# A change to a kernel

A Trainium2 kernel in Tile. Each change is traced through the code before it is run; then its result is given, and at the end why.

## The inputs

From the reference program:

~~~python
kernel_name = 'mk_xattn_ffn_d2_seqx_r8_df4a0a'
~~~

The reference program's inputs, by name, type and shape:

~~~text
x: float32 [64, 64, 128]
ctx_768: float32 [64, 64, 96]
mask_BxS_bf1: bool [64, 64]
mask_BxS2_bf1: bool [64, 64]
L0_xattn_Wq: float32 [128, 128]
L0_xattn_Wk: float32 [96, 128]
L0_xattn_Wv: float32 [96, 128]
L0_xattn_W_film_in: float32 [128, 256]
L0_xattn_b_film_in: float32 [256]
L0_xattn_W_film_out: float32 [128, 256]
L0_xattn_b_film_out: float32 [256]
L0_xattn_g_norm_in: float32 [128]
L0_xattn_b_norm_in: float32 [128]
L0_xattn_g_norm_out: float32 [128]
L0_xattn_b_norm_out: float32 [128]
L0_xattn_g_ffn: float32 [128]
L0_xattn_b_ffn: float32 [128]
L0_xattn_W1: float32 [128, 512]
L0_xattn_b1: float32 [512]
L0_xattn_W2: float32 [512, 128]
L0_xattn_b2: float32 [128]
L0_xattn_log_dt: float32 [128]
L0_xattn_A_re: float32 [128, 64]
L0_xattn_A_im: float32 [128, 64]
L0_xattn_C_re: float32 [128, 64]
L0_xattn_C_im: float32 [128, 64]
L0_xattn_D_skip: float32 [128]
L0_xattn_mod_gate: float32 []
L0_ffn_rw1: float32 [128, 512]
L0_ffn_rb1: float32 [512]
L0_ffn_rw2: float32 [512, 8]
L0_ffn_rb2: float32 [8]
L0_ffn_ew1: float32 [8, 128, 512]
L0_ffn_eb1: float32 [8, 512]
L0_ffn_ew2: float32 [8, 512, 128]
L0_ffn_eb2: float32 [8, 128]
L1_xattn_Wq: float32 [128, 128]
L1_xattn_bq: float32 [128]
L1_xattn_Wk: float32 [96, 128]
L1_xattn_bk: float32 [128]
L1_xattn_Wv: float32 [96, 128]
L1_xattn_bv: float32 [128]
L1_xattn_Wo: float32 [128, 128]
L1_xattn_bo: float32 [128]
L1_xattn_scale: float32 [1]
L1_ffn_Wg: float32 [8, 128]
L1_ffn_W1: float32 [8, 256, 128]
L1_ffn_b1: float32 [8, 256]
L1_ffn_A1: float32 [8, 16, 128]
L1_ffn_B1: float32 [8, 256, 16]
L1_ffn_W2: float32 [8, 128, 256]
L1_ffn_b2: float32 [8, 128]
L1_ffn_A2: float32 [8, 16, 256]
L1_ffn_B2: float32 [8, 128, 16]
L1_ffn_W3: float32 [8, 256, 128]
L1_ffn_b3: float32 [8, 256]
L1_ffn_A3: float32 [8, 16, 128]
L1_ffn_B3: float32 [8, 256, 16]
~~~

## The kernel

This version passes the check below. Parts that the changes do not touch are left out, as marked.

~~~python
import math
from contextlib import ExitStack
import numpy as np
import concourse.bass as bass
import concourse.tile as tile
from concourse import mybir
from concourse._compat import with_exitstack
# ... lines 8 to 13 stand in the diff
ALU = mybir.AluOpType
AX = mybir.AxisListType
PSUM = bass.MemoryType.PSUM
DRAM = bass.MemoryType.DRAM
P = 128
NT = 32
NG = 8
GT = 4
EPS = 1e-5
TAKEN = -3.0e38
MASKED = -1.0e30
# ... lines 25 to 30 stand in the diff
    ("log_dt", 1), ("D_skip", 1), ("g_ffn", 1), ("b_ffn", 1), ("b1", 4), ("rb1", 4),
    ("bq", 1), ("bk", 1), ("bv", 1), ("eb1", 32), ("lb1", 16), ("lb3", 16),
    ("A_re", 64), ("A_im", 64), ("C_re", 64), ("C_im", 64),
):
    PV[_n] = (_at, _w)
    _at += _w
NPV = _at
RV = {}
# ... lines 39 to 45 stand in the diff
NRV = _at
def bc(ap, axis, n):
    a = ap.unsqueeze(axis)
    shape = list(a.shape)
    shape[axis] = n
    return a.to_broadcast(shape)
def pipelined(stages, beside=()):
    todo, live, beside = list(stages), [], list(beside)
    end = object()
    while todo or live:
        if todo:
            live.append(todo.pop(0))
        live = [s for s in live if next(s, end) is not end]
        beside = [s for s in beside if next(s, end) is not end]
    for s in beside:
        for _ in s:
            pass
@with_exitstack
def fused_kernel(ctx: ExitStack, tc: tile.TileContext, d, out):
    nc = tc.nc
    V, A, G, T = nc.vector, nc.scalar, nc.gpsimd, nc.tensor
    cst = ctx.enter_context(tc.tile_pool(name="cst", bufs=1))
    wk = ctx.enter_context(tc.tile_pool(name="wk", bufs=2))
    sm = ctx.enter_context(tc.tile_pool(name="sm", bufs=3))
    pst = ctx.enter_context(tc.tile_pool(name="pst", bufs=2, space=PSUM))
    psm = ctx.enter_context(tc.tile_pool(name="psm", bufs=4, space=PSUM))
    pss = ctx.enter_context(tc.tile_pool(name="pss", bufs=2, space=PSUM))
    dram = ctx.enter_context(tc.tile_pool(name="dram", bufs=1, space=DRAM))
    def pt():
        return pst.tile([P, 512], F32, tag="t", name="pt")
    def pm():
        return psm.tile([P, 512], F32, tag="m", name="pm")
    def ps():
        return pss.tile([P, 512], F32, tag="s", name="ps")
    def w4(tag, **kw):
        return wk.tile([P, GT, P], F32, tag=tag, name=tag, **kw)
    x_v = d["x"].rearrange("(n p) c -> p n c", p=P)
    ctx_v = d["ctx"].rearrange("(n p) c -> p n c", p=P)
    out_v = out.rearrange("(n p) c -> p n c", p=P)
    X = []
    for g in range(NG):
        X.append(cst.tile([P, GT, P], F32, tag=f"X{g}", name=f"X{g}"))
    ctxT = [cst.tile([96, 512], F32, tag=f"ctxT{g}", name=f"ctxT{g}") for g in range(NG)]
    nc.sync.dma_start(X[0], x_v[:, 0:GT, :])
    pv = cst.tile([P, NPV], F32, name="pv")
    nc.sync.dma_start(pv, d["pv"])
    rv = cst.tile([P, NRV], F32, name="rv")
    nc.scalar.dma_start(rv, d["rv"].to_broadcast([P, NRV]))
    def col(name, i=0):
        a, _ = PV[name]
        return pv[:, a + i : a + i + 1]
    def cols(name):
        a, w = PV[name]
        return pv[:, a : a + w]
    def row(name):
        a, w = RV[name]
        return rv[:, a : a + w]
    def load(name, shape, src, eng=nc.sync):
        t = cst.tile(shape, F32, tag=name, name=name)
        eng.dma_start(t, src)
        return t
    Wq0 = load("Wq0", [P, P], d["Wq0"])
    Wk0 = load("Wk0", [96, P], d["Wk0"])
    Wv0 = load("Wv0", [96, P], d["Wv0"])
    WF = load("WF", [P, 512], d["WF"])
    vm8 = cst.tile([P, NT, 64], U8, name="vm8")
    for b2 in range(2):
        nc.scalar.dma_start(
            vm8[64 * b2 : 64 * b2 + 64],
            bc(d["vmask"].rearrange("(n two) g -> two n g", two=2)[b2], 0, 64),
        )
    tm8 = cst.tile([P, NT], U8, name="tm8")
    nc.scalar.dma_start(tm8, d["tmask"])
    W1 = load("W1", [P, 512], d["W1"])
    W2 = load("W2", [P, 4, P], d["W2"].rearrange("(c p) e -> p c e", p=P))
    rw1 = load("rw1", [P, 512], d["rw1"])
    rw2 = load("rw2", [P, 4, E8], d["rw2"].rearrange("p (c e) -> p c e", e=E8))
    Wq1 = load("Wq1", [P, P], d["Wq1"])
    Wk1 = load("Wk1", [96, P], d["Wk1"])
# ... lines 125 to 131 stand in the diff
    G.memset(ones, 1.0)
    mhalf = cst.tile([P, GT], F32, name="mhalf")
    G.memset(mhalf, -0.5)
    tri = cst.tile([P, P], F32, name="tri")
    G.affine_select(
        out=tri, in_=ones, compare_op=ALU.is_gt, fill=0.0, base=0, pattern=[[1, P]], channel_multiplier=-1
    )
    I2 = cst.tile([P, 64], F32, name="I2")
    V.tensor_tensor(I2, ident[:, 0:64], ident[:, 64:128], ALU.add)
    def block_mask(name, width, n):
        m = cst.tile([P, n], F32, tag=name, name=name)
        G.affine_select(
            out=m, in_=ones[:, 0:n], compare_op=ALU.is_ge, fill=0.0, base=0,
            pattern=[[-width, n]], channel_multiplier=1,
        )
        G.affine_select(
            out=m, in_=m, compare_op=ALU.is_ge, fill=0.0, base=width - 1,
            pattern=[[width, n]], channel_multiplier=-1,
        )
        return m
    m32 = block_mask("m32", 32, 4)
    m64 = block_mask("m64", 64, 2)
    m8 = block_mask("m8", 8, 16)
    mh = cst.tile([P, 4], F32, name="mh")
# ... lines 156 to 161 stand in the diff
    mg = row("mod_gate")
    V.tensor_scalar(WF, WF, mg, None, ALU.mult)
    fb = cst.tile([P, 512], F32, name="fb")
    V.tensor_scalar(fb[:, 0:256], row("bf_in"), mg, None, ALU.mult)
# ... lines 166 to 178 stand in the diff
            V.bn_stats(st[:, j, :], src[:, j, :])
        mv = keep if keep is not None else sm.tile([P, GT, 2], F32, tag="mv", name="mv")
        for j in range(GT):
            V.bn_aggr(mv[:, j, :], st[:, j, :])
        ve = sm.tile([P, GT], F32, tag="ve", name="ve")
        G.tensor_scalar(ve, mv[:, :, 1], EPS, None, ALU.add)
        G.tensor_tensor(mv[:, :, 1], ve, mhalf, ALU.pow)
        return mv
    def ln_apply(dst, src, mv):
        for j in range(GT):
            V.tensor_scalar(dst[:, j, :], src[:, j, :], mv[:, j, 0:1], mv[:, j, 1:2], ALU.subtract, ALU.mult)
# ... lines 190 to 196 stand in the diff
    stat = [big.tile([P, GT, 2], F32, tag=f"stat{g}", name=f"stat{g}") for g in range(NG)]
    cT = [big.tile([P, 512], F32, tag=f"cT{g}", name=f"cT{g}") for g in range(NG)]
    XC = [big.tile([P, P, 16], F32, tag=f"XC{h}", name=f"XC{h}") for h in range(2)]
    BT = big.tile([P, P, 64], F32, name="BT")
    def s4d_kernel():
        bt, x1 = BT.rearrange("p d l -> p (d l)"), XC[1].rearrange("p d n -> p (d n)")
        place = {}
        def s(tag, n=64, parts=P):
            at = place.setdefault(tag, sum(-(-w // 64) * 64 for w in width.values()))
            width[tag] = n
            assert at + n <= 2048
            return x1[0:parts, at : at + n]
        width = {}
        def tt(o, a, b, op, eng=G):
            eng.tensor_tensor(o, a, b, op)
            return o
        Are, Aim, Cre, Cim = (cols(n) for n in ("A_re", "A_im", "C_re", "C_im"))
        ebase = s("ebase")
        G.memset(ebase, math.e)
        fix = 1.0 - math.log(float(np.float32(math.e)))
        def exp_to(o, x, n):
            t = s("exc", n)
            G.tensor_tensor(o, ebase[:, 0:n], x, ALU.pow)
            G.tensor_scalar(t, x, fix, 1.0, ALU.mult, ALU.add)
            G.tensor_tensor(o, o, t, ALU.mult)
        dt = s("dt", 1)
        exp_to(dt, col("log_dt"), 1)
# ... lines 224 to 228 left out
        yield
        V.reciprocal(q, q)
        V.tensor_scalar(q, q, 2.0, None, ALU.mult)
        are, th = s("are"), s("th")
        V.tensor_scalar(are, Are, dt, None, ALU.mult)
        V.tensor_scalar(th, Aim, dt, None, ALU.mult)
        er = s("er")
        exp_to(er, are, 64)
# ... lines 237 to 246 left out
        A.activation(sn, th, AF.Sin)
        A.activation(sh, th, AF.Sin, scale=0.5)
        yield
        cs = s("cs")
        tt(cs, sh, sh, ALU.mult)
        G.tensor_scalar(cs, cs, -2.0, 1.0, ALU.mult, ALU.add)
# ... lines 253 to 313 left out
        G.affine_select(
            out=flip, in_=flip, compare_op=ALU.not_equal, fill=1.0, base=-63,
            pattern=[[1, 127]], channel_multiplier=1,
# ... lines 317 to 329 left out
    wa = l0.enter_context(tc.tile_pool(name="wa", bufs=2))
    SC0 = 1.0 / float(np.sqrt(32).astype(np.float32))
    def attn0(g, pp, sh):
        if pp == 0:
# ... lines 334 to 337 left out
            mv = ln_stats(X[g], stat[g])
# ... lines 339 to 345 left out
            xT = wk.tile([P, 512], F32, tag="xT", name="xT")
# ... lines 347 to 375 left out
        mx = wa.tile([P, 8, 4, 8], F32, tag="mx", name="mx")
# ... lines 377 to 398 left out
        for b2 in range(2):
            A.activation(am2[:, :, b2, :], am, AF.Copy, scale=m64[:, b2 : b2 + 1])
        if pp == 0:
            mv = ln_stats(sh["xt"])
# ... lines 403 to 410 left out
        if pp == 0:
            sh["amT"] = wa.tile([P, 512], F32, tag="amT", name="amT")
        amT = sh["amT"]
        A.copy(amT[:, 256 * pp : 256 * pp + 256], t[:, 0:256])
        if pp == 0:
            return
        v = pm()
        for j in range(GT):
            T.matmul(v[:, j * P : (j + 1) * P], ctxT[g][:, j * P : (j + 1) * P], Wv0, start=True, stop=True)
        Vg = wa.tile([P, GT, P], F32, tag="Vg", name="Vg")
        A.copy(Vg.rearrange("p j c -> p (j c)"), v)
        c = pm()
        for j in range(GT):
            T.matmul(c[:, j * P : (j + 1) * P], Vg[:, j, :], amT[:, j * P : (j + 1) * P], start=True, stop=True)
        A.copy(cT[g], c)
        yield
# ... lines 427 to 436 left out
    def film(g, pp, which):
        f_ps = pm()
        for jj in range(2):
            j = 2 * pp + jj
            T.matmul(
# ... lines 442 to 444 left out
        f = wa.tile([P, 2, 256], F32, tag="f", name="f")
        V.tensor_tensor(
            f, f_ps.rearrange("p (j c) -> p j c", j=2), bc(fb[:, 256 * which : 256 * which + 256], 1, 2), ALU.add
        )
        return f
    def conv(h):
        for d0 in range(0, P, 32):
            for b2 in range(2):
                r = slice(64 * b2, 64 * b2 + 64)
                y = pm()
                for dd in range(32):
                    T.matmul(
                        y[r, dd * 16 : (dd + 1) * 16], BT[r, d0 + dd, :], XC[h][r, d0 + dd, :],
                        start=True, stop=True,
                    )
                A.copy(XC[h][r, d0 : d0 + 32, :].rearrange("p d n -> p (d n)"), y[r, :])
            yield
    def post0(g):
        xt = w4("xt")
        ln_apply(xt, X[g], stat[g])
        xs = w4("xl")
        n0 = (GT * g) % 16
        for pp in range(2):
            f = film(g, pp, 1)
            yv = XC[g // 4][:, :, n0 + 2 * pp : n0 + 2 * pp + 2].rearrange("p d n -> p n d")
            xp = xs[:, 2 * pp : 2 * pp + 2, :]
# ... lines 471 to 481 stand in the diff
        V.tensor_scalar(hT, t, col("g_ffn"), col("b_ffn"), ALU.mult, ALU.add)
        gl = wa.tile([P, 4, 512], F32, tag="big", name="gl")
        for c in range(4):
            h_ps = pm()
            T.matmul(h_ps, W1[:, c * P : (c + 1) * P], hT, start=True, stop=True)
            A.activation(gl[:, c, :], h_ps, AF.Gelu, bias=col("b1", c))
        yield
        o = pm()
        for j in range(GT):
            for c in range(4):
                T.matmul(
                    o[:, j * P : (j + 1) * P], gl[:, c, j * P : (j + 1) * P], W2[:, c, :],
                    start=(c == 0), stop=(c == 3),
                )
# ... lines 496 to 502 stand in the diff
        G.tensor_tensor(X[g], X[g], on, ALU.add)
    def convolutions():
        yield from s4d_kernel()
        shared[4]["free"] = True
        for h in range(2):
            while "done" not in shared[4 * h + 3]:
                yield
            yield from conv(h)
    shared = [{} for _ in range(NG)]
    pipelined(
        [attn0(g, pp, shared[g]) for g in range(NG) for pp in range(2)]
        + [iter(()), iter(())] + [post0(g) for g in range(4)],
        [convolutions()],
    )
# ... lines 517 to 548 stand in the diff
        hr = we.tile([P, 4, 512], F32, tag="h", name="hr")
        for c in range(4):
            h_ps = pm()
            T.matmul(h_ps, rw1[:, c * P : (c + 1) * P], xT, start=True, stop=True)
            A.activation(hr[:, c, :], h_ps, AF.Relu, bias=col("rb1", c))
        yield
        l_ps = ps()
        for j in range(GT):
            for c in range(4):
                T.matmul(
                    l_ps[:, j * E8 : (j + 1) * E8], hr[:, c, j * P : (j + 1) * P], rw2[:, c, :],
                    start=(c == 0), stop=(c == 3),
                )
        lg = sm.tile([P, GT, E8], F32, tag="lg", name="lg")
        V.tensor_tensor(
            lg, l_ps[:, 0 : GT * E8].rearrange("p (j e) -> p j e", e=E8), bc(row("rb2"), 1, GT), ALU.add
# ... lines 565 to 571 stand in the diff
            V.tensor_tensor(cum[:, n0 + j + 1, :], cum[:, n0 + j, :], sel[:, j, :], ALU.add)
        p_ps = ps()
        T.matmul(p_ps[:, 0 : GT * E8], tri, sel.rearrange("p j e -> p (j e)"), start=True, stop=False)
        T.matmul(
            p_ps[:, 0 : GT * E8], ones, cum[:, n0:n1, :].rearrange("p j e -> p (j e)"), start=False, stop=True
        )
        po = sm.tile([P, 2, GT, E8], F32, tag="po", name="po")
        V.tensor_tensor(
            po, oh, bc(p_ps[:, 0 : GT * E8].rearrange("p (j e) -> p j e", e=E8), 1, 2), ALU.mult
# ... lines 581 to 597 stand in the diff
        for j in range(GT):
            V.max(mx[:, j, :], lg[:, j, :])
            V.max_index(ix[:, j, :], mx[:, j, :], lg[:, j, :])
        ef = sm.tile([P, 2, GT], F32, tag="ef", name="ef")
        V.tensor_copy(ef, ix[:, :, 0:2].rearrange("p j k -> p k j"))
        oh = sm.tile([P, 2, GT, E8], F32, tag="oh", name="oh")
# ... lines 604 to 621 stand in the diff
        yield
        h = we.tile([P, 4, 512], F32, tag="h", name="h")
        for c in range(4):
            h_ps = pm()
            T.matmul(h_ps, ew1[:, e, c * P : (c + 1) * P], dT, start=True, stop=True)
            if c % 2:
                V.tensor_scalar(h[:, c, :], h_ps, col("eb1", 4 * e + c), 0.0, ALU.add, ALU.max)
            else:
                A.activation(h[:, c, :], h_ps, AF.Relu, bias=col("eb1", 4 * e + c))
        yield
        o = pm()
        for j in range(4):
            for c in range(4):
                T.matmul(
                    o[:, j * P : (j + 1) * P], h[:, c, j * P : (j + 1) * P], ew2[:, e, c, :],
                    start=(c == 0), stop=(c == 3),
# ... lines 638 to 646 stand in the diff
        V.tensor_scalar(w[:, 0, :], w[:, 1, :], 1.0, None, ALU.add)
# ... lines 648 to 705 stand in the diff
            V.tensor_tensor(wv, u, wv, ALU.add)
    vmk = w1.tile([P, 8, 2, 8], F32, name="vmk")
    for a in range(2):
        V.tensor_copy(vmk[:, :, a, :], m64[:, a : a + 1].unsqueeze(2).to_broadcast([P, 8, 8]))
    smk = w1.tile([P, 4, 2, 2], F32, name="smk")
    for a in range(2):
        V.tensor_copy(smk[:, :, a, :], m64[:, a : a + 1].unsqueeze(2).to_broadcast([P, 4, 2]))
    Vz = [w1.tile([P, 8, 16, 9], F32, tag=f"Vz{i}", name=f"Vz{i}") for i in range(2)]
    for i in range(2):
        V.tensor_copy(
            Vz[i][:, :, :, 8], bc(vmk[:, :, :, 0].rearrange("p a b -> p (a b)"), 1, 8)
# ... lines 717 to 722 stand in the diff
            G.tensor_tensor(X[g], X[g], bc(row("bo"), 1, GT), ALU.add)
            k = pm()
            T.matmul(k, Wk1, ctxT[g], start=True, stop=True)
            kb = wf.tile([P, 512], F32, tag="kb", name="kb")
            A.activation(kb, k, AF.Identity, bias=col("bk"))
            t = to_features(xn)
            xT = wk.tile([P, 512], F32, tag="xT", name="xT")
            A.copy(xT, t)
            q = pm()
            T.matmul(q, Wq1, xT, start=True, stop=True)
            qb = wf.tile([P, 512], F32, tag="qb", name="qb")
            A.activation(qb, q, AF.Identity, bias=col("bq"))
            sh["Qz"] = Qz = wf.tile([P, 8, 4, 64], F32, tag="Qz", name="Qz")
            sh["Kz"] = Kz = wf.tile([P, 8, 4, 64], F32, tag="Kz", name="Kz")
            kv, qv = kb.rearrange("p (b k) -> p b k", k=64), qb.rearrange("p (b q) -> p b q", q=64)
            for i in range(4):
                A.activation(Kz[:, :, i, :], kv, AF.Copy, scale=mh[:, i : i + 1])
            for i in range(4):
                V.tensor_scalar(Qz[:, :, i, :], qv, rms[:, i : i + 1], None, ALU.mult)
        yield
        vz = Vz[g % 2]
        if j % 2 == 0:
            v = pm()
            for b in range(4):
                for i in range(2):
                    T.matmul(
# ... lines 749 to 757 left out
        for b in (2 * j, 2 * j + 1):
            s_ps = pm()
            for rr in range(2):
                T.matmul(
# ... lines 762 to 765 left out
            mxs = sm.tile([P, 8], F32, tag="mxs", name="mxs")
            V.tensor_reduce(mxs, sv, AX.X, ALU.max)
            e = wf.tile([P, 8, 64], F32, tag="e1", name="e1", bufs=4)
            V.tensor_tensor(e, sv, bc(mxs, 2, 64), ALU.subtract)
            A.activation(e, e, AF.Exp)
            es.append(e.rearrange("p h k -> p (h k)"))
        yield
        av = pss.tile([P, 2, 144], F32, tag="s", name="av")
        for bb in range(2):
            t = pt()
            for i in range(4):
                T.transpose(t[:, i * P : (i + 1) * P], es[bb][:, i * P : (i + 1) * P], ident)
            eT = wf.tile([P, 512], F32, tag="eT", name="eT")
            A.copy(eT, t)
            vb = vz[:, 2 * j + bb].rearrange("p (rr r2 hp h2) c -> p rr hp r2 (h2 c)", rr=2, r2=2, hp=2)
            for i in range(4):
                T.matmul(
# ... lines 783 to 785 left out
        yield
        a9 = av.rearrange("p b (h c) -> p (b h) c", c=9)
        rc = sm.tile([P, 2, 16], F32, tag="rc", name="rc")
        V.reciprocal(rc.rearrange("p b h -> p (b h)"), a9[:, :, 8])
        V.tensor_tensor(rc, rc, bc(smk.rearrange("p a b c -> p (a b c)"), 1, 2), ALU.mult)
        on = wf.tile([P, 2, P], F32, tag="on", name="on")
        V.tensor_tensor(
            on.rearrange("p b (h c) -> p (b h) c", c=8), a9[:, :, 0:8],
            bc(rc.rearrange("p b h -> p (b h)"), 2, 8), ALU.mult,
        )
        yield
        o_ps = ps()
        for bb in range(2):
            T.matmul(o_ps[:, 64 * bb : 64 * bb + 64], on[:, bb, :], I2, start=True, stop=True)
        if j == 0:
            sh["oT"] = wf.tile([P, 512], F32, tag="oT", name="oT")
        oT = sh["oT"]
        A.activation(oT[:, j * P : (j + 1) * P], o_ps[:, 0:P], AF.Identity, bias=col("bv"))
        if j < GT - 1:
            return
        yield
        o = pm()
# ... lines 808 to 822 stand in the diff
        l_ps = ps()
        for j in range(GT):
# ... lines 825 to 875 stand in the diff
        "g_ffn": f(a0 + "g_ffn")[:, None], "b_ffn": f(a0 + "b_ffn")[:, None],
        "b1": chunks(f(a0 + "b1")), "rb1": chunks(f(f0 + "rb1")),
        "bq": f(a1 + "bq")[:, None], "bk": f(a1 + "bk")[:, None], "bv": f(a1 + "bv")[order][:, None],
        "eb1": chunks(f(f0 + "eb1").ravel()), "lb1": chunks(f(f1 + "b1").ravel()),
        "lb3": chunks(f(f1 + "b3").ravel()),
        "A_re": f(a0 + "A_re"), "A_im": f(a0 + "A_im"), "C_re": f(a0 + "C_re"), "C_im": f(a0 + "C_im"),
# ... lines 882 to 888 stand in the diff
    d = {
        "x": f("x").reshape(-1, P),
        "ctx": f("ctx_768").reshape(-1, 96),
        "tmask": f("mask_BxS_bf1").reshape(NT, P).T.view(np.uint8),
        "vmask": f("mask_BxS2_bf1").view(np.uint8),
        "pv": np.concatenate([vec[n] for n in PV], axis=1),
        "rv": np.concatenate([rows[n] for n in RV])[None, :],
        "Wq0": f(a0 + "Wq"), "Wk0": f(a0 + "Wk"), "Wv0": f(a0 + "Wv"),
        "WF": np.concatenate([f(a0 + "W_film_in"), f(a0 + "W_film_out")], axis=1),
# ... lines 898 to 915 stand in the diff
    import concourse.bacc as bacc
    from concourse.bass_utils import run_bass_kernel_spmd
    arrays = {f"in_{k}": v for k, v in _layout(inputs).items()}
    nc = bacc.Bacc("TRN2", target_bir_lowering=False, num_devices=1)
    d = {
        k[3:]: nc.dram_tensor(k, v.shape, mybir.dt.from_np(v.dtype), kind="ExternalInput").ap()
        for k, v in arrays.items()
    }
    out = nc.dram_tensor("out_0", (NT * P, P), F32, kind="ExternalOutput").ap()
    with tile.TileContext(nc) as tc:
        fused_kernel(tc, d, out)
    r = run_bass_kernel_spmd(nc, [arrays], core_ids=[0])
    return r.results[0]["out_0"].reshape(_SHAPE)
~~~

## The check

Each version is built for the chip and then run in the instruction-level simulator with its race detector on. The run must end, and the outputs must be finite and agree with the reference within bounds. A version can fail by a data race, a semaphore race, a deadlock, NaN or inf, wrong values, a read of memory that it has not written, or a refusal by the build. The simulator fills memory that was never written with NaN and refuses most reads of bytes that still belong to an earlier tile. Tile gives a tile its slot at its first write; tiles of one tag take their slots in the order in which the code first writes them, while other ready work may be reordered; a deadlock over slots is found when the kernel is built. The race detector takes semaphore waits and drains, with what follows from them, as order. Queue order serves between TensorE's matmuls and transposes, except in the row-tile case below; on another engine it does not order a compute instruction's write after an earlier compute instruction's read, whatever the distance. It also counts as data races, when nothing orders them, two engines on one PSUM bank and 32-partition quadrant, reads included; two matmuls from different row tiles of one tiling mode into one bank and quadrant; and two Pool instructions in which different Q7 cores both read or both write the same 16 partitions, the cores being counted from each operand's start partition. A wait on an engine's compute instruction covers its earlier compute instructions. Most reads of SBUF or PSUM bytes last written under another tensor's name are refused, padding included.

## Change 1, to the kernel above

~~~diff
--- before.py
+++ after.py
@@ -8,6 +8,7 @@
 from concourse.masks import make_identity
 F32 = mybir.dt.float32
 I32 = mybir.dt.int32
+BF16 = mybir.dt.bfloat16
 U32 = mybir.dt.uint32
 U8 = mybir.dt.uint8
 AF = mybir.ActivationFunctionType
@@ -25,6 +26,13 @@
 E8 = 8
 CAP = 512
 NSLOT = E8 * CAP
+NTOK = NT * P
+RW = 132
+DEST, WT, FLAG = P, P + 1, P + 2
+NOWHERE = 1 << 20
+REG = NTOK + P
+NT1 = 2 * NT + E8 - 1
+TB = 72
 PV = {}
 _at = 0
 for _n, _w in (
@@ -39,7 +47,7 @@
 _at = 0
 for _n, _w in (
     ("g_in", 128), ("b_in", 128), ("g_out", 128), ("b_out", 128), ("b2", 128), ("bo", 128),
-    ("eb2", 1024), ("bf_in", 256), ("bf_out", 256), ("rb2", 8), ("mod_gate", 1), ("scale", 1),
+    ("bf_in", 256), ("bf_out", 256), ("rb2", 8), ("mod_gate", 1), ("scale", 1),
 ):
     RV[_n] = (_at, _w)
     _at += _w
@@ -125,7 +133,6 @@
     Wv1 = load("Wv1", [96, P], d["Wv1"])
     Wo1 = load("Wo1", [P, P], d["Wo1"])
     WgT = load("WgT", [P, E8], d["WgT"])
-    lb2 = load("lb2", [E8, P], d["lb2"])
     ident = cst.tile([P, P], F32, name="ident")
     make_identity(nc, ident)
     ones = cst.tile([P, P], F32, name="ones")
@@ -156,6 +163,13 @@
     V.tensor_reduce(mh, m8.rearrange("p (r h) -> p h r", h=4), AX.X, ALU.add)
     iota8 = cst.tile([P, E8], F32, name="iota8")
     G.iota(iota8, pattern=[[1, E8]], base=0, channel_multiplier=0, allow_small_or_imprecise_dtypes=True)
+    tok = cst.tile([P, 2, NT], I32, name="tok")
+    G.iota(tok, pattern=[[NTOK, 2], [P, NT]], base=0, channel_multiplier=1)
+    empty = cst.tile([P, RW], F32, name="empty")
+    G.memset(empty, 0.0)
+    nowhere = cst.tile([P, 1], I32, name="nowhere")
+    G.memset(nowhere, NOWHERE)
+    V.tensor_copy(empty[:, DEST : DEST + 1].bitcast(I32), nowhere)
     tm4 = cst.tile([P, NT], F32, name="tm4")
     V.tensor_copy(tm4, tm8)
     V.tensor_scalar(tm4, tm4, 0.25, None, ALU.mult)
@@ -166,13 +180,19 @@
     V.tensor_scalar(fb[:, 256:512], row("bf_out"), mg, None, ALU.mult)
     V.tensor_scalar(fb[:, 0:128], fb[:, 0:128], 1.0, None, ALU.add)
     V.tensor_scalar(fb[:, 256:384], fb[:, 256:384], 1.0, None, ALU.add)
-    disp = dram.tile([NSLOT, P], F32, name="disp")
-    eo_d = dram.tile([NSLOT, P], F32, name="eo_d")
+    disp = dram.tile([NSLOT, RW], F32, name="disp")
+    nc.sync.dma_start(disp.rearrange("(p a) c -> p a c", p=P), bc(empty, 1, NSLOT // P))
+    Y0 = dram.tile([2 * NTOK, P], F32, name="Y0")
     zero = cst.tile([P, 512], F32, name="zero")
     G.memset(zero, 0.0)
     nc.sync.dma_start(
-        disp.rearrange("(p a b) c -> p a (b c)", p=P, b=4), bc(zero, 1, NSLOT // P // 4)
+        Y0.rearrange("(p a b) c -> p a (b c)", p=P, b=4), bc(zero, 1, 2 * NTOK // P // 4)
     )
+    D1 = dram.tile([E8 * REG + P, RW], F32, name="D1")
+    nc.scalar.dma_start(D1[E8 * REG : E8 * REG + P, :], empty)
+    Y1 = dram.tile([2 * NTOK, P], F32, name="Y1")
+    Y0_v = Y0.rearrange("(k n p) c -> p k n c", k=2, p=P)
+    Y1_v = Y1.rearrange("(k n p) c -> p k n c", k=2, p=P)
     def ln_stats(src, keep=None):
         st = sm.tile([P, GT, 6], F32, tag="st", name="st")
         for j in range(GT):
@@ -190,7 +210,7 @@
     def to_features(src):
         t = pt()
         for j in range(GT):
-            T.transpose(t[:, j * P : (j + 1) * P], src[:, j, :], ident)
+            T.transpose(t[:, j * P : (j + 1) * P], src[:, j, 0:P], ident)
         return t
     l0 = ExitStack()
     big = l0.enter_context(tc.tile_pool(name="big", bufs=1))
@@ -471,11 +491,11 @@
             V.tensor_tensor(xp, yv, f[:, :, 0:128], ALU.mult)
             V.tensor_tensor(xp, xp, f[:, :, 128:256], ALU.add)
         G.tensor_tensor(xs, xt, xs, ALU.add)
-        xtb = w4("xtb", bufs=3)
+        xtb = wa.tile([P, GT, P], F32, tag="xtb", name="xtb", bufs=3)
         G.tensor_tensor(xtb, xs, bc(row("b2"), 1, GT), ALU.add)
         mv = ln_stats(xs)
         yield
-        hn = w4("hn")
+        hn = wa.tile([P, GT, P], F32, tag="hn", name="hn")
         ln_apply(hn, xs, mv)
         t = to_features(hn)
         hT = wk.tile([P, 512], F32, tag="xT", name="hT")
@@ -496,7 +516,7 @@
         yield
         V.tensor_tensor(xtb, o.rearrange("p (j c) -> p j c", j=GT), xtb, ALU.add)
         mv = ln_stats(xtb)
-        on = w4("hn")
+        on = wa.tile([P, GT, P], F32, tag="hn", name="on")
         ln_apply(on, xtb, mv)
         G.tensor_tensor(on, on, bc(row("g_out"), 1, GT), ALU.mult)
         G.tensor_tensor(on, on, bc(row("b_out"), 1, GT), ALU.add)
@@ -517,32 +537,34 @@
     pipelined([post0(g) for g in range(4, NG)])
     l0.close()
     lw = ctx.enter_context(tc.tile_pool(name="lw", bufs=1))
-    W1e = lw.tile([P, E8, 256], F32, name="W1e")
-    W3e = lw.tile([P, E8, 256], F32, name="W3e")
+    WE = lw.tile([P, E8, 516], F32, name="WE")
+    W1e, W3e = WE[:, :, 0:256], WE[:, :, 256:512]
     W2e = lw.tile([P, E8, 2, P], F32, name="W2e")
     nc.sync.dma_start(W1e, d["lW1"].rearrange("p (e h) -> p e h", e=E8))
     nc.sync.dma_start(W3e, d["lW3"].rearrange("p (e h) -> p e h", e=E8))
+    V.tensor_copy(WE[:, :, 512:514], cols("lb1").rearrange("p (e c) -> p e c", c=2))
+    V.tensor_copy(WE[:, :, 514:516], cols("lb3").rearrange("p (e c) -> p e c", c=2))
     nc.sync.dma_start(W2e, d["lW2"].rearrange("p (e c h) -> p e c h", e=E8, c=2))
     l1 = ExitStack()
     ew = l1.enter_context(tc.tile_pool(name="ew", bufs=1))
     we = l1.enter_context(tc.tile_pool(name="we", bufs=2))
     ew1 = ew.tile([P, E8, 512], F32, name="ew1")
+    eb2 = ew.tile([P, E8 * P], F32, name="eb2")
+    nc.scalar.dma_start(eb2, d["eb2"].to_broadcast([P, E8 * P]))
     ew2 = ew.tile([P, E8, 4, P], F32, name="ew2")
     for e in range(E8):
         nc.sync.dma_start(ew1[:, e, :], d["ew1"][e])
         nc.sync.dma_start(ew2[:, e, :, :], d["ew2"][e].rearrange("(c p) k -> p c k", p=P))
-    ldif = ew.tile([P, NT], F32, name="ldif")
-    kept = ew.tile([P, 2, NT], F32, name="kept")
-    gidx = ew.tile([P, 2, NT], I32, name="gidx")
     sidx = ew.tile([P, 2, NT], I32, name="sidx")
     cum = ew.tile([P, NT + 1, E8], F32, name="cum")
     V.memset(cum[:, 0, :], 0.0)
     def route(g):
         n0, n1 = GT * g, GT * g + GT
         mv = ln_stats(X[g])
-        xn = we.tile([P, GT, P], F32, tag="xn", name="xn", bufs=5)
-        ln_apply(xn, X[g], mv)
-        t = to_features(xn)
+        xr = [we.tile([P, GT, RW], F32, tag=f"xr{k}", name=f"xr{k}", bufs=4) for k in range(2)]
+        ln_apply(xr[0][:, :, 0:P], X[g], mv)
+        G.tensor_copy(xr[1][:, :, 0:P], xr[0][:, :, 0:P])
+        t = to_features(xr[0])
         xT = wk.tile([P, 512], F32, tag="xT", name="xT")
         A.copy(xT, t)
         yield
@@ -565,7 +587,10 @@
         )
         yield
         mx, oh, ef = top2(lg)
-        V.tensor_tensor(ldif[:, n0:n1], mx[:, :, 1], mx[:, :, 0], ALU.subtract)
+        for k in range(2):
+            V.tensor_tensor(xr[k][:, :, WT], mx[:, :, 1], mx[:, :, 0], ALU.subtract)
+            V.memset(xr[k][:, :, FLAG:RW], 1.0 - k)
+            V.tensor_copy(xr[k][:, :, DEST].bitcast(I32), tok[:, k, n0:n1])
         sel = sm.tile([P, GT, E8], F32, tag="sel", name="sel")
         V.tensor_tensor(sel, oh[:, 0], oh[:, 1], ALU.add)
         for j in range(GT):
@@ -581,17 +606,14 @@
         )
         pos = sm.tile([P, 2, GT], F32, tag="pos", name="pos")
         V.tensor_reduce(pos, po, AX.X, ALU.add)
-        V.tensor_scalar(kept[:, :, n0:n1], pos, float(CAP), None, ALU.is_lt)
         pc = sm.tile([P, 2, GT], F32, tag="pc", name="pc")
-        V.tensor_scalar(pc, pos, CAP - 1.0, None, ALU.min)
-        V.scalar_tensor_tensor(pc, ef, float(CAP), pc, ALU.mult, ALU.add)
-        V.tensor_copy(gidx[:, :, n0:n1], pc)
+        V.scalar_tensor_tensor(pc, ef, float(CAP), pos, ALU.mult, ALU.add)
         V.tensor_scalar(pos, pos, float(CAP), 65536.0, ALU.is_ge, ALU.mult)
         V.tensor_tensor(pos, pos, pc, ALU.add)
         V.tensor_copy(sidx[:, :, n0:n1], pos)
         for j in range(GT):
             for k in range(2):
-                scatter(xn[:, j, :], sidx[:, k, n0 + j : n0 + j + 1])
+                scatter(disp, xr[k][:, j, :], sidx[:, k, n0 + j : n0 + j + 1], NSLOT)
     def top2(lg):
         mx = sm.tile([P, GT, 8], F32, tag="mx8", name="mx8")
         ix = sm.tile([P, GT, 8], U32, tag="ix8", name="ix8")
@@ -604,18 +626,26 @@
         for k in range(2):
             V.tensor_tensor(oh[:, k], bc(iota8, 1, GT), bc(ef[:, k, :], 2, E8), ALU.is_equal)
         return mx, oh, ef
-    scattered = []
-    def scatter(rows, idx):
+    scattered = {}
+    def scatter(dst, rows, idx, n):
         q = G.indirect_dma_start(
-            out=disp[:, :], out_offset=bass.IndirectOffsetOnAxis(ap=idx, axis=0),
-            in_=rows, in_offset=None, bounds_check=NSLOT - 1, oob_is_err=False,
-        )
-        for o in scattered:
-            tc.declare_no_dep(q.ins, o.ins, reason="every slot is written by one token at most")
-        scattered.append(q)
+            out=dst[:, :], out_offset=bass.IndirectOffsetOnAxis(ap=idx, axis=0),
+            in_=rows, in_offset=None, bounds_check=n - 1, oob_is_err=False,
+        )
+        alone(dst, q)
+    def alone(dst, q):
+        for o in scattered.setdefault(dst.name, []):
+            tc.declare_no_dep(q.ins, o.ins, reason="the writes are to different rows")
+        scattered[dst.name].append(q)
     def expert(e):
-        dx = we.tile([P, 4, P], F32, tag="dx", name="dx")
+        dx = we.tile([P, 4, RW], F32, tag="dx", name="dx", bufs=4)
         nc.sync.dma_start(dx, disp[e * CAP : (e + 1) * CAP, :].rearrange("(s p) c -> p s c", p=P))
+        w = sm.tile([P, 2, 4], F32, tag="ew", name="ew")
+        A.activation(w[:, 0, :], dx[:, :, WT], AF.Exp)
+        V.tensor_scalar(w[:, 1, :], w[:, 0, :], 1.0, None, ALU.add)
+        V.reciprocal(w[:, 1, :], w[:, 1, :])
+        V.tensor_tensor(w[:, 0, :], w[:, 0, :], dx[:, :, FLAG], ALU.max)
+        V.tensor_tensor(w[:, 0, :], w[:, 0, :], w[:, 1, :], ALU.mult)
         t = to_features(dx)
         dT = wk.tile([P, 512], F32, tag="xT", name="dT")
         V.tensor_copy(dT, t)
@@ -638,9 +668,11 @@
                 )
         eo = we.tile([P, 4, P], F32, tag="eo", name="eo")
         V.tensor_tensor(
-            eo, o.rearrange("p (j c) -> p j c", j=4), bc(row("eb2")[:, e * P : (e + 1) * P], 1, 4), ALU.add
-        )
-        nc.sync.dma_start(eo_d[e * CAP : (e + 1) * CAP, :].rearrange("(s p) c -> p s c", p=P), eo)
+            eo, o.rearrange("p (j c) -> p j c", j=4), bc(eb2[:, e * P : (e + 1) * P], 1, 4), ALU.add
+        )
+        V.tensor_tensor(eo, eo, bc(w[:, 0, :], 2, P), ALU.mult)
+        for j in range(4):
+            scatter(Y0, eo[:, j, :], dx[:, j, DEST : DEST + 1].bitcast(I32), 2 * NTOK)
     def pair_weights(dif, n, pool):
         w = pool.tile([P, 2, n], F32, tag="pw", name="pw")
         A.activation(w[:, 1, :], dif, AF.Exp)
@@ -648,58 +680,41 @@
         V.reciprocal(w[:, 0, :], w[:, 0, :])
         V.tensor_tensor(w[:, 1, :], w[:, 1, :], w[:, 0, :], ALU.mult)
         return w
-    def combine(g, w):
-        for j in range(GT):
-            n = GT * g + j
-            for k in range(2):
-                ga = we.tile([P, P], F32, tag="ga", name="ga", bufs=8)
-                G.indirect_dma_start(
-                    out=ga, out_offset=None, in_=eo_d[:, :],
-                    in_offset=bass.IndirectOffsetOnAxis(ap=gidx[:, k, n : n + 1], axis=0),
-                    bounds_check=NSLOT - 1, oob_is_err=False,
-                )
-                V.scalar_tensor_tensor(X[g][:, j, :], ga, w[:, k, n : n + 1], X[g][:, j, :], ALU.mult, ALU.add)
     pipelined([route(g) for g in range(NG)])
     pipelined([expert(e) for e in range(E8)])
-    w = pair_weights(ldif, NT, ew)
-    V.tensor_tensor(w, w, kept, ALU.mult)
-    for g in range(NG):
-        combine(g, w)
     l1.close()
     rms = lw.tile([P, 4], F32, name="rms")
     V.tensor_scalar(rms, m32, row("scale"), None, ALU.mult)
     l2 = ExitStack()
+    wg = ctx.enter_context(tc.tile_pool(name="wg", bufs=2))
     wf = l2.enter_context(tc.tile_pool(name="wf", bufs=2))
     w1 = l2.enter_context(tc.tile_pool(name="wf1", bufs=1))
-    low = w1.tile([P, E8 * 384], F32, name="low")
-    lo = {}
-    for i, n in enumerate("132"):
-        at = 0
-        for m in "AB":
-            src = d["l" + m + n]
-            part = low[32 * i : 32 * i + 16, at : at + src.shape[1]]
-            nc.sync.dma_start(part, src)
-            lo[m + n] = part.rearrange("r (e k) -> r e k", e=E8)
-            at += src.shape[1]
     def merge():
         for e in range(0, E8, 2):
+            low = w1.tile([80, 2, 384], F32, tag="low", name="low", bufs=2)
+            lo = {}
+            for i, n in enumerate("132"):
+                part = low[32 * i : 32 * i + 16]
+                nc.sync.dma_start(part, d["lAB" + n].rearrange("r (e k) -> r e k", e=E8)[:, e : e + 2, :])
+                wa_ = 256 if n == "2" else 128
+                lo["A" + n], lo["B" + n] = part[:, :, 0:wa_], part[:, :, wa_:384]
             for W, a_, b_ in ((W1e, "A1", "B1"), (W3e, "A3", "B3")):
                 yield
                 u = pm()
                 for i in range(2):
                     T.matmul(
-                        u[:, 256 * i : 256 * i + 256], lo[a_][:, e + i, :], lo[b_][:, e + i, :],
+                        u[:, 256 * i : 256 * i + 256], lo[a_][:, i, :], lo[b_][:, i, :],
                         start=True, stop=True,
                     )
-                wv = W[:, e : e + 2, :].rearrange("p e h -> p (e h)")
-                V.tensor_tensor(wv, u, wv, ALU.add)
+                wv = W[:, e : e + 2, :]
+                V.tensor_tensor(wv, u.rearrange("p (e h) -> p e h", e=2), wv, ALU.add)
             yield
             u = pm()
             for i in range(2):
                 for c in range(2):
                     at = (2 * i + c) * P
                     T.matmul(
-                        u[:, at : at + P], lo["A2"][:, e + i, c * P : (c + 1) * P], lo["B2"][:, e + i, :],
+                        u[:, at : at + P], lo["A2"][:, i, c * P : (c + 1) * P], lo["B2"][:, i, :],
                         start=True, stop=True,
                     )
             wv = W2e[:, e : e + 2].rearrange("p e c h -> p (e c h)")
@@ -717,6 +732,10 @@
         )
     def attn1(g, j, sh):
         if j == 0:
+            for k in range(2):
+                y0 = wf.tile([P, GT, P], F32, tag="y0", name="y0")
+                nc.sync.dma_start(y0, Y0_v[:, k, GT * g : GT * g + GT, :])
+                G.tensor_tensor(X[g], X[g], y0, ALU.add)
             mv = ln_stats(X[g])
             xn = w4("xt")
             ln_apply(xn, X[g], mv)
@@ -808,15 +827,16 @@
         for i in range(GT):
             T.matmul(o[:, i * P : (i + 1) * P], oT[:, i * P : (i + 1) * P], Wo1, start=True, stop=True)
         V.tensor_tensor(X[g], o.rearrange("p (j c) -> p j c", j=GT), X[g], ALU.add)
-    shared = [{} for _ in range(NG)]
-    pipelined([attn1(g, j, shared[g]) for g in range(NG) for j in range(GT)], [merge()])
-    l2.close()
-    wg = ctx.enter_context(tc.tile_pool(name="wg", bufs=2))
-    def ffn1(g):
+    cum1 = lw.tile([P, NT + 1, E8], F32, name="cum1")
+    V.memset(cum1[:, 0, :], 0.0)
+    sidx1 = lw.tile([P, 2, NT], I32, name="sidx1")
+    def gate1(g):
+        n0, n1 = GT * g, GT * g + GT
         mv = ln_stats(X[g])
-        xn = w4("xt")
-        ln_apply(xn, X[g], mv)
-        t = to_features(xn)
+        xr = [wg.tile([P, GT, RW], F32, tag=f"xr{k}", name=f"xr{k}") for k in range(2)]
+        ln_apply(xr[0][:, :, 0:P], X[g], mv)
+        G.tensor_copy(xr[1][:, :, 0:P], xr[0][:, :, 0:P])
+        t = to_features(xr[0])
         xT = wk.tile([P, 512], F32, tag="xT", name="xT")
         A.copy(xT, t)
         yield
@@ -825,51 +845,146 @@
             T.matmul(l_ps[:, j * E8 : (j + 1) * E8], xT[:, j * P : (j + 1) * P], WgT, start=True, stop=True)
         lg = sm.tile([P, GT, E8], F32, tag="lg", name="lg")
         V.tensor_copy(lg, l_ps[:, 0 : GT * E8].rearrange("p (j e) -> p j e", e=E8))
-        mx, oh, _ = top2(lg)
+        mx, oh, ef = top2(lg)
         dif = sm.tile([P, GT], F32, tag="dif", name="dif")
         V.tensor_tensor(dif, mx[:, :, 1], mx[:, :, 0], ALU.subtract)
         w = pair_weights(dif, GT, sm)
-        V.tensor_tensor(oh, oh, bc(w, 3, E8), ALU.mult)
-        gate = sm.tile([P, GT, E8], F32, tag="gate", name="gate")
-        V.tensor_tensor(gate, oh[:, 0], oh[:, 1], ALU.add)
-        t = ps()
-        for j in range(GT):
-            T.transpose(t[0:E8, j * P : (j + 1) * P], gate[:, j, :], ident)
-        gT = wg.tile([E8, 512], F32, tag="gT", name="gT")
-        V.tensor_copy(gT, t[0:E8, :])
-        yield
-        b_ps = pm()
-        for j in range(GT):
-            T.matmul(b_ps[:, j * P : (j + 1) * P], gT[:, j * P : (j + 1) * P], lb2, start=True, stop=True)
-        V.tensor_tensor(X[g], b_ps.rearrange("p (j c) -> p j c", j=GT), X[g], ALU.add)
+        for k in range(2):
+            V.tensor_copy(xr[k][:, :, WT], w[:, k, :])
+            V.tensor_copy(xr[k][:, :, DEST].bitcast(I32), tok[:, k, n0:n1])
+            V.memset(xr[k][:, :, FLAG:RW], 0.0)
+        sel = sm.tile([P, GT, E8], F32, tag="sel", name="sel")
+        V.tensor_tensor(sel, oh[:, 0], oh[:, 1], ALU.add)
+        for j in range(GT):
+            V.tensor_tensor(cum1[:, n0 + j + 1, :], cum1[:, n0 + j, :], sel[:, j, :], ALU.add)
+        p_ps = ps()
+        T.matmul(p_ps[:, 0 : GT * E8], tri, sel.rearrange("p j e -> p (j e)"), start=True, stop=False)
+        T.matmul(
+            p_ps[:, 0 : GT * E8], ones, cum1[:, n0:n1, :].rearrange("p j e -> p (j e)"), start=False, stop=True
+        )
+        po = sm.tile([P, 2, GT, E8], F32, tag="po", name="po")
+        V.tensor_tensor(
+            po, oh, bc(p_ps[:, 0 : GT * E8].rearrange("p (j e) -> p j e", e=E8), 1, 2), ALU.mult
+        )
+        pos = sm.tile([P, 2, GT], F32, tag="pos", name="pos")
+        V.tensor_reduce(pos, po, AX.X, ALU.add)
+        V.scalar_tensor_tensor(sidx1[:, :, n0:n1], ef, float(REG), pos, ALU.mult, ALU.add)
+        for k in range(2):
+            for j in range(GT):
+                scatter(D1, xr[k][:, j, :], sidx1[:, k, n0 + j : n0 + j + 1], E8 * REG)
+    lb2 = lw.tile([1, E8 * P], F32, name="lb2")
+    nc.sync.dma_start(lb2, d["lb2"])
+    b2s = lw.tile([96, E8 * P], BF16, name="b2s")
+    G.memset(b2s, 0.0)
+    ones96 = lw.tile([96, P], BF16, name="ones96")
+    G.memset(ones96, 1.0)
+    for i in range(3):
+        part = b2s[32 * i : 32 * i + 1, :]
+        V.tensor_copy(part, lb2)
+        if i < 2:
+            V.tensor_tensor(lb2, lb2, part, ALU.subtract)
+    b2v = b2s.rearrange("p (e c) -> p e c", e=E8)
+    it8 = lw.tile([1, TB, E8], F32, name="it8")
+    G.iota(it8, pattern=[[1, TB], [0, E8]], base=0, channel_multiplier=0, allow_small_or_imprecise_dtypes=True)
+    itp = lw.tile([1, TB], F32, name="itp")
+    G.iota(itp, pattern=[[P, TB]], base=0, channel_multiplier=0, allow_small_or_imprecise_dtypes=True)
+    ire = lw.tile([1, E8], F32, name="ire")
+    G.iota(ire, pattern=[[REG, E8]], base=0, channel_multiplier=0, allow_small_or_imprecise_dtypes=True)
+    le8 = lw.tile([1, E8, E8], F32, name="le8")
+    G.affine_select(
+        out=le8, in_=bc(ones[0:1, 0:E8], 1, E8), compare_op=ALU.is_ge, fill=0.0, base=0,
+        pattern=[[1, E8], [-1, E8]], channel_multiplier=0,
+    )
+    te = lw.tile([1, TB], I32, name="te")
+    tr = lw.tile([1, TB], I32, name="tr")
+    def tables():
+        n_ps = ps()
+        T.matmul(n_ps[:, 0:E8], ones, cum1[:, NT, :], start=True, stop=True)
+        cnt = n_ps[0:1, 0:E8]
+        pr = lw.tile([1, E8], I32, name="pr")
+        V.tensor_tensor(pr, cnt, ire, ALU.add)
         for e in range(E8):
-            gg = wg.tile([P, 2, 512], F32, tag="gg", name="gg")
-            for c in range(2):
-                h1 = pm()
-                T.matmul(h1, W1e[:, e, c * P : (c + 1) * P], xT, start=True, stop=True)
-                h3 = pm()
-                T.matmul(h3, W3e[:, e, c * P : (c + 1) * P], xT, start=True, stop=True)
-                s1 = wg.tile([P, 512], F32, tag="s1", name="s1", bufs=3)
-                A.activation(s1, h1, AF.Silu, bias=col("lb1", 2 * e + c))
-                V.scalar_tensor_tensor(gg[:, c, :], h3, col("lb3", 2 * e + c), s1, ALU.add, ALU.mult)
-            y = pss.tile([P, 512], F32, tag="s", name="y")
-            for j in range(GT):
-                for c in range(2):
-                    T.matmul(
-                        y[:, j * P : (j + 1) * P], gg[:, c, j * P : (j + 1) * P], W2e[:, e, c, :],
-                        start=(c == 0), stop=(c == 1),
-                    )
-            yg = wg.tile([P, GT, P], F32, tag="yg", name="yg", bufs=3)
-            V.tensor_tensor(yg, y.rearrange("p (j c) -> p j c", j=GT), bc(gate[:, :, e], 2, P), ALU.mult)
-            G.tensor_tensor(X[g], X[g], yg, ALU.add)
+            r = nc.sync.value_load(pr[0:1, e : e + 1], min_val=e * REG, max_val=e * REG + NTOK)
+            alone(D1, nc.sync.dma_start(D1[bass.ds(r, P), :], empty))
+        tl = lw.tile([1, E8], F32, name="tl")
+        V.tensor_scalar(tl, cnt, 1.0 / P, 127.0 / 256.0, ALU.mult, ALU.add)
+        V.tensor_scalar(tl, tl, 12582912.0, None, ALU.add)
+        V.tensor_scalar(tl, tl, -12582912.0, None, ALU.add)
+        ts = lw.tile([1, E8, E8], F32, name="ts")
+        V.tensor_tensor(ts, le8, bc(tl, 1, E8), ALU.mult)
+        ce = lw.tile([1, E8], F32, name="ce")
+        V.tensor_reduce(ce, ts, AX.X, ALU.add)
+        past = lw.tile([1, TB, E8], F32, name="past")
+        V.tensor_tensor(past, it8, bc(ce, 1, TB), ALU.is_ge)
+        tf = lw.tile([1, TB], F32, name="tf")
+        V.tensor_reduce(tf, past, AX.X, ALU.add)
+        V.tensor_scalar(te, tf, E8 - 1.0, None, ALU.min)
+        V.tensor_scalar(tl, tl, -float(P), float(REG), ALU.mult, ALU.add)
+        V.tensor_tensor(past, past, bc(tl, 1, TB), ALU.mult)
+        V.tensor_reduce(tf, past, AX.X, ALU.add)
+        V.tensor_tensor(tf, tf, itp, ALU.add)
+        V.tensor_scalar(tr, tf, float(E8 * REG), None, ALU.min)
+    def ffn1(t):
+        at = nc.sync.value_load(tr[0:1, t : t + 1], min_val=0, max_val=E8 * REG)
+        dx = wh.tile([P, RW], F32, tag="dx1", name="dx1", bufs=6)
+        nc.sync.dma_start(dx, D1[bass.ds(at, P), :])
+        ev = V.value_load(te[0:1, t : t + 1], min_val=0, max_val=E8 - 1)
+        w = wh.tile([P, 516], F32, tag="w1", name="w1", bufs=4)
+        V.tensor_copy(w, WE[:, bass.ds(ev, 1), :].rearrange("p e h -> p (e h)"))
+        yield
+        x_ps = pt()
+        T.transpose(x_ps[:, 0:P], dx[:, 0:P], ident)
+        xT = wh.tile([P, P], F32, tag="xT1", name="xT1", bufs=3)
+        A.copy(xT, x_ps[:, 0:P])
+        yield
+        h = pm()
+        for c in range(4):
+            T.matmul(h[:, c * P : (c + 1) * P], w[:, c * P : (c + 1) * P], xT, start=True, stop=True)
+        s1 = wh.tile([P, 2, P], F32, tag="s1", name="s1", bufs=3)
+        gg = wh.tile([P, 2, P], F32, tag="gg", name="gg", bufs=3)
+        for c in range(2):
+            A.activation(s1[:, c, :], h[:, c * P : (c + 1) * P], AF.Silu, bias=w[:, 512 + c : 513 + c])
+            V.scalar_tensor_tensor(
+                gg[:, c, :], h[:, 256 + c * P : 384 + c * P], w[:, 514 + c : 515 + c], s1[:, c, :], ALU.add, ALU.mult
+            )
+        yield
+        ep = T.value_load(te[0:1, t : t + 1], min_val=0, max_val=E8 - 1)
+        y = ps()
+        T.matmul(y[:, 0:P], ones96, b2v[:, bass.ds(ep, 1), :], start=True, stop=False)
+        for c in range(2):
+            T.matmul(y[:, 0:P], gg[:, c, :], W2e[:, bass.ds(ep, 1), c, :], start=False, stop=(c == 1))
+        yo = wh.tile([P, P], F32, tag="yo", name="yo", bufs=4)
+        A.activation(yo, y[:, 0:P], AF.Copy, scale=dx[:, WT : WT + 1])
+        scatter(Y1, yo, dx[:, DEST : DEST + 1].bitcast(I32), 2 * NTOK)
+    def finish(g):
+        for k in range(2):
+            y1 = wh.tile([P, GT, P], F32, tag="y1", name="y1", bufs=4)
+            (nc.sync, nc.scalar)[k].dma_start(y1, Y1_v[:, k, GT * g : GT * g + GT, :])
+            V.tensor_tensor(X[g], X[g], y1, ALU.add)
         nc.sync.dma_start(out_v[:, GT * g : GT * g + GT, :], X[g])
-    pipelined([ffn1(g) for g in range(NG)])
+    shared = [{} for _ in range(NG)]
+    work = []
+    for g in range(NG):
+        work += [attn1(g, j, shared[g]) for j in range(GT)]
+        if g > 0:
+            work.append(gate1(g - 1))
+    work += [iter(()), iter(()), iter(()), gate1(NG - 1)]
+    pipelined(work, [merge()])
+    l2.close()
+    wh = ctx.enter_context(tc.tile_pool(name="wh", bufs=2))
+    tables()
+    pipelined([ffn1(t) for t in range(NT1)])
+    for g in range(NG):
+        finish(g)
 _SHAPE = (64, 64, 128)
 def _layout(i):
     f = lambda n: np.asarray(i[n])
     a0, f0, a1, f1 = "L0_xattn_", "L0_ffn_", "L1_xattn_", "L1_ffn_"
     def chunks(v):
         return v.reshape(-1, P).T
+    def low(a, b):
+        ab = [f(f1 + a).transpose(1, 0, 2), f(f1 + b).transpose(2, 0, 1)]
+        return np.concatenate(ab, axis=2).reshape(16, -1)
     order = np.arange(P).reshape(2, 2, 2, 2, 8).transpose(0, 2, 1, 3, 4).ravel()
     vec = {
         "log_dt": f(a0 + "log_dt")[:, None], "D_skip": f(a0 + "D_skip")[:, None],
@@ -882,7 +997,7 @@
     }
     rows = {
         "g_in": f(a0 + "g_norm_in"), "b_in": f(a0 + "b_norm_in"), "g_out": f(a0 + "g_norm_out"),
-        "b_out": f(a0 + "b_norm_out"), "b2": f(a0 + "b2"), "bo": f(a1 + "bo"), "eb2": f(f0 + "eb2").ravel(),
+        "b_out": f(a0 + "b_norm_out"), "b2": f(a0 + "b2"), "bo": f(a1 + "bo"),
         "bf_in": f(a0 + "b_film_in"), "bf_out": f(a0 + "b_film_out"), "rb2": f(f0 + "rb2"),
         "mod_gate": f(a0 + "mod_gate").reshape(1), "scale": f(a1 + "scale").reshape(1),
     }
@@ -898,18 +1013,13 @@
         "W1": f(a0 + "W1"), "W2": f(a0 + "W2"),
         "rw1": f(f0 + "rw1"),
         "rw2": f(f0 + "rw2").reshape(4, P, E8).transpose(1, 0, 2).reshape(P, -1),
-        "ew1": f(f0 + "ew1"), "ew2": f(f0 + "ew2"),
+        "ew1": f(f0 + "ew1"), "ew2": f(f0 + "ew2"), "eb2": f(f0 + "eb2").reshape(1, -1),
         "Wq1": f(a1 + "Wq"), "Wk1": f(a1 + "Wk"), "Wv1": f(a1 + "Wv"), "Wo1": f(a1 + "Wo")[order],
-        "WgT": f(f1 + "Wg").T, "lb2": f(f1 + "b2"),
+        "WgT": f(f1 + "Wg").T, "lb2": f(f1 + "b2").reshape(1, -1),
         "lW1": f(f1 + "W1").transpose(2, 0, 1).reshape(P, -1),
         "lW3": f(f1 + "W3").transpose(2, 0, 1).reshape(P, -1),
         "lW2": f(f1 + "W2").reshape(E8, P, 2, P).transpose(3, 0, 2, 1).reshape(P, -1),
-        "lA1": f(f1 + "A1").transpose(1, 0, 2).reshape(16, -1),
-        "lA2": f(f1 + "A2").transpose(1, 0, 2).reshape(16, -1),
-        "lA3": f(f1 + "A3").transpose(1, 0, 2).reshape(16, -1),
-        "lB1": f(f1 + "B1").transpose(2, 0, 1).reshape(16, -1),
-        "lB2": f(f1 + "B2").transpose(2, 0, 1).reshape(16, -1),
-        "lB3": f(f1 + "B3").transpose(2, 0, 1).reshape(16, -1),
+        "lAB1": low("A1", "B1"), "lAB2": low("A2", "B2"), "lAB3": low("A3", "B3"),
     }
     return {k: np.ascontiguousarray(v) for k, v in d.items()}
 def kernel(**inputs):
~~~

### Trace

1. Hunks in order.
- Constants: `RW = 132`, `DEST, WT, FLAG` = 128, 129, 130, `REG = 4224`, `NT1 = 71`, `TB = 72`. `eb2` leaves `rv` and the `lb2` load moves.
- New `tok`, `empty`, `nowhere`. `disp` widens to RW. New DRAM tiles `Y0`, `D1`, `Y1`.
- `to_features` reads `0:P`. Tags `xtb` and `hn` move to `wa`.
- `WE` [P,8,516] holds `W1e`, `W3e` and the biases. `eb2` is loaded in `ew`.
- `route` writes `xr0`/`xr1` rows and scatters them into `disp`. `expert` weights its rows and scatters into `Y0`. `combine` is removed.
- Pool `wg` now opens before `wf` and `wf1`. `low` is loaded per expert pair with bufs=2.
- `attn1` adds `Y0` into `X[g]`.
- New `gate1`, `b2s`, `tables`, a dynamic `ffn1` and `finish`. `_layout` gains `lAB*`.

2. Are the row tiles fully written before they are scattered? In `route`, columns 0:128 come from `ln_apply` and the Pool copy, 129 from the subtract, 130:132 from the memset and 128 from `tok`. All 132 are covered, and `gate1` covers the same set. `tok[p,k,n] = 4096k + 128n + p` runs from 0 to 8191 and matches `Y0_v`'s `(k n p)`.

3. First-layer experts. `pc = ef*512 + pos`, plus 65536 when `pos >= 512`, so dropped tokens exceed `bounds_check` 4095 and are skipped. Their `Y0` rows keep the zero prefill. The weight for k=0 (FLAG 1) is max(exp(dif), 1) = 1, because dif ≤ 0, times 1/(1+exp(dif)). For k=1 (FLAG 0) it is exp(dif)/(1+exp(dif)). Both match `pair_weights`. Empty slots carry DEST 2^20, beyond 8191, and are skipped. The DEST bits move only by DMA and I32 copies, with values below 2^24.

4. Slots under `pipelined`. `xr` in `route` (bufs=4) is written in the first segment and read in the last of about four, so four generators are live at once. `dx` in `expert` (bufs=4) spans three segments. The `ew` tag (bufs=3) spans the same three. At tick t, `expert(t-2)` issues its last read before `expert(t)` writes, since older stages step first. In `gate1`, `xr` has bufs=2 over two segments. In `ffn1`, `dx1` (bufs=6) spans four segments and `w1` (bufs=4) spans three. No slot cycle forms.

5. Does `gate1(g)` follow the last write of `X[g]`? The visible yields of `attn1` number about five, plus any in lines 749 to 757, 762 to 765 and 783 to 785, which are left out. `gate1(g)` starts five entries after `attn1(g,3)`, behind the four `attn1(g+1,·)` entries. The printed yields are: after Qz, after es, after av, after `on`, and after `oT`. That gives six segments, the sixth issued five ticks after the start. At that tick the older generator steps first, so the `X[g]` add precedes `ln_stats`. For g=7, `work` holds `attn1(7,3)`, `gate1(6)`, three empty iterators, then `gate1(7)`, again five entries later. The count closes exactly for the printed yields. A further yield in the omitted lines cannot be seen.

6. `tables`. `ones @ cum1[:, NT, :]` sums over partitions to give the count per expert. `pr = cnt + e*4224` marks where 128 `empty` rows go; at most 4096+128 rows are used, inside REG. `tl = cnt/128 + 127/256`, rounded:
- cnt=0 gives 0.496, so 0.
- cnt=1 gives 0.504, so 1.
- cnt=128 gives 1.496, so 1.
- cnt=129 gives 2.

This is the ceiling. The tiles total at most 64+7 = 71 = NT1. `tr = 128t + Σ past·(REG − 128·tl)` equals e·REG + 128·(t − ce[e−1]). Past the last tile, the sum is 8·REG + 128·(t − total), clamped to the `empty` block at 8·REG. Every row read is therefore written. Every token has two rows, so all 8192 rows of `Y1` are written before `finish`.

7. Ordering on `D1`. `alone(D1, …)` drops dependencies among the scatters and the padding DMAs, whose static range covers the scatters. The rows actually written are disjoint: scatters fill [e·REG, e·REG+cnt) and padding starts at cnt. The initial block at 8·REG is outside both. The readers in `ffn1` are not passed to `alone`. `Y1` destinations are distinct except for the skipped NOWHERE rows.

8. PSUM in `ffn1`. `h` is one bank. ScalarE reads `h[:, cP:]` for Silu and VectorE reads `h[:, 256+cP:]`. The Trainium skill, "PSUM — Partial Sum Buffer", counts two engines on one bank and quadrant as a collision, reads included. Tile's bank tracking serializes same-bank pairs of engines within a tensor, which orders ScalarE c=1 against VectorE c=0. The group into `y` has K=96 (`ones96`), then K=128. Both start at partition 0, so they use the same row tile and queue order serves. `start=True` is on the first matmul only. In `merge`, `lo` at partitions 0, 32 and 64 each write their own `pm()` tile.

9. The `b2s` split. For i=0, `V.tensor_tensor(lb2, lb2, part, ALU.subtract)` has both inputs at partition 0. For i=1, `part = b2s[32:33, :]` starts at partition 32, while `lb2` is `[1, 1024]` at partition 0, and `i < 2` still holds. Both inputs are in SBUF and start in different quadrants. The Trainium skill, "VectorE: DVE Perf Modes", states that the compiler back end compares the start partitions of a `tensor_tensor`'s SBUF inputs and refuses the instruction with NCC_IBIR297 when they differ. Tile's extra waits for such an instruction address the hang, not this check. The check builds each version for the chip, so this instruction meets that refusal on every schedule. The single-input copies `V.tensor_copy(part, lb2)` to partitions 32 and 64 are not among the instructions compared.

10. Pools and space. `l2.close()` releases `wf1` and `wf`. `wg` opened earlier on `ctx`, so the release order is nested, and `wh` opens afterwards. Several tiles in `lw` are created after `l1` and `l2` open. `lw` gains about 4 KiB for `lb2`, 2 KiB for `b2s`, 2×2.3 KiB for `it8` and `past`, and 1 KiB for `cum1`. `wg` adds 8.25 KiB during attention, and `y0` adds 4 KiB. `low` shrinks from 12 KiB to 6 KiB and `rv` by 4 KiB. The total cannot be formed from the printed lines. Any overflow would also be a refusal at build.

11. Other operands. The register-offset moving operands `b2v[:, ds(ep,1), :]` and `W2e[:, ds(ep,1), c, :]` are three-dimensional. The Trainium skill does not say whether these, or a bf16 matmul followed by fp32 matmuls in one group, are refused. The Pool instructions added have no PSUM operands.

12. Weighing. The index arithmetic, coverage of `D1` and `Y1`, and slot counts close. The certain fault is step 9: at i=1, `V.tensor_tensor(lb2, lb2, part, …)` reads partitions 0 and 32. It arises at build time, before any simulation. The possible faults rank below it: a race report on the `D1` writers, or an unseen yield upsetting step 5. The forecast is a refusal by the build.

Verdict before the run: the build refuses it (chance of passing: 24 in 100).

### Result

The version passed the check.

## Why change 1 passed

A near version read memory that it had not written, or went out of bounds:

~~~text
RuntimeError: Attempt to read data for sbuf tensor xr0_4076 (id: 444) accessed memory that's potentially conflicting with
  - gl_3948 (line 503, id: 425)
~~~

From that version to this one:

~~~diff
--- before.py
+++ after.py
@@ -590,5 +590,5 @@
         for k in range(2):
             V.tensor_tensor(xr[k][:, :, WT], mx[:, :, 1], mx[:, :, 0], ALU.subtract)
-            V.memset(xr[k][:, :, FLAG : FLAG + 1], 1.0 - k)
+            V.memset(xr[k][:, :, FLAG:RW], 1.0 - k)
             V.tensor_copy(xr[k][:, :, DEST].bitcast(I32), tok[:, k, n0:n1])
         sel = sm.tile([P, GT, E8], F32, tag="sel", name="sel")
~~~

The place where the near version broke is the routed row in `route`. `scatter(disp, xr[k][:, j, :], …)` reads all `RW = 132` columns. Columns 0:128 come from `ln_apply` or the Pool copy, 128 from `tok`, and 129 from the subtract. `V.memset(xr[k][:, :, FLAG:RW], 1.0 - k)` fills 130 and 131.

The near version wrote `FLAG : FLAG + 1`, so column 131 had no writer. Its message names `xr0` against `gl`, a tile of the pool `wa`, which is closed at `l0.close()`. The refused read is the scatter: the other printed reads of `xr` in `route` take only columns 0:128. The deciding rule comes from the check and the message: most reads of bytes that still belong to an earlier tile are refused, padding included.

`V.tensor_tensor(lb2, lb2, part, ALU.subtract)` at i=1 stands in the passing version, with inputs at partitions 0 and 32. The Trainium skill, "VectorE: DVE Perf Modes", states that the compiler back end refuses such an instruction, yet this build accepted it; the two conflict only if this build runs that check. A run on a chip was not made, and the simulator pass does not settle it.

The trace in hindsight. Step 9 went wrong: "The check builds each version for the chip, so this instruction meets that refusal on every schedule." The partitions, 0 and 32, were read correctly. The step assumed that this build runs the compiler back end's NCC_IBIR297 comparison. The step also noted Tile's extra waits for such an instruction, a sign that Tile schedules it, and set that aside. Step 12 then called the fault "certain".

Step 5 miscounted "five entries after `attn1(g,3)`". That holds for g=0 and g=7. For g=1 to 6, `gate1(g-1)` also stands between, which makes six. The order still holds.

Step 2 closed the real risk correctly. The race on the `D1` writers and the unseen yield named in step 12 caused no failure in the run.

To carry over. Before forecasting a refusal from a rule of the compiler back end, ask whether this build applies that check to the instruction. When a row tile is widened and then moved whole by DMA, list a writer for every column, padding included.
